# A change to a kernel

A Trainium2 kernel in raw Bass. Each change is traced through the code before it is run; then its result is given, and at the end why.

## The inputs

The reference program's inputs, by name, type and shape:

~~~text
x: float32 [4, 1024, 512]
cond_64: float32 [4, 64]
mask_BxS_bf1: bool [4, 1024]
L0_cond_g_norm: float32 [512]
L0_cond_Wq: float32 [512, 1024]
L0_cond_Wkv: float32 [512, 128]
L0_cond_q_scale: float32 [64]
L0_cond_k_scale: float32 [64]
L0_cond_null_attn_bias: float32 [16]
L0_cond_w0: float32 [1, 512]
L0_cond_b0: float32 [512]
L0_cond_g0: float32 [512]
L0_cond_w1: float32 [512, 512]
L0_cond_b1: float32 [512]
L0_cond_g1: float32 [512]
L0_cond_w2: float32 [512, 16]
L0_cond_b2: float32 [16]
L0_cond_Wout: float32 [1024, 512]
L0_cond_g_out: float32 [512]
L1_cond_wt: float32 [8, 512]
L1_cond_wg: float32 [8, 64]
L1_cond_w_gate: float32 [8, 512, 256]
L1_cond_w_up: float32 [8, 512, 256]
L1_cond_w_down: float32 [8, 256, 512]
L1_cond_sw_gate: float32 [512, 512]
L1_cond_sw_up: float32 [512, 512]
L1_cond_sw_down: float32 [512, 512]
~~~

## The kernel

This version passes the check below. Parts that the changes do not touch are left out, as marked.

~~~python
from contextlib import ExitStack
import concourse.bass as bass
from concourse import mybir
P = 128
F32 = mybir.dt.float32
F32R = mybir.dt.float32r
I32 = mybir.dt.int32
U32 = mybir.dt.uint32
ALU = mybir.AluOpType
ACT = mybir.ActivationFunctionType
AX = mybir.AxisListType
B, S, D = 4, 1024, 512
H, DH = 16, 64
KD = D // P
NT = S // P
G = 2
NG = H // G
VW = DH + 1
WQKV = H * DH + 2 * DH + H
KVC = H * DH
NE, MD, SMD = 8, 256, 512
T = B * S
NTT = T // P
NS = NTT // 2
SLOTS = 2 * NTT + NE
LN_EPS = 1e-5
NORM_EPS = 1e-12
HEAD = 40.0
LIFT = 24
# ... lines 30 to 36 left out
class Chain:
    def __init__(self, eng, sem):
        self.eng, self.sem, self.base, self.n = eng, sem, 0, 0
    def link(self, ins):
        ins.then_inc(self.sem, 1)
        self.n += 1
        self.eng.wait_ge(self.sem, self.base + self.n)
def newton(dve, ch, y, y0, v, t, f):
    ch.link(dve.tensor_tensor(t, y0, y0, ALU.mult))
    ch.link(dve.tensor_tensor(t, t, v, ALU.mult))
    ch.link(dve.tensor_scalar(t, t, -0.5 * f * f * f, 1.5 * f, ALU.mult, ALU.add))
    return dve.tensor_tensor(y, y0, t, ALU.mult)
def setup(nc, a, sb, dr, sem):
    HW = NT * D
    with ExitStack() as ctx:
        def tmp(name, shape, dt=F32):
            return ctx.enter_context(nc.sbuf_tensor(name, shape, dt))
        def psum(name, shape):
            return ctx.enter_context(nc.psum_tensor(name, shape, F32))
# ... lines 56 to 62 left out
        st = tmp("st", [P, NT, 6])
        mv = tmp("mv", [P, NT, 2])
        ve = tmp("ve", [P, NT])
        y0 = tmp("y0", [P, NT])
        nt = tmp("nt", [P, NT])
        rs = tmp("rs", [P, NT])
# ... lines 69 to 97 left out
        def _(sp):
# ... lines 99 to 116 left out
            for q in range(4):
                if q >= 2:
                    sp.wait_ge(s_flip, 8 * (q - 1))
                src = bass.AP(dr["bias"].tensor, 4 * q * (P + S), [[1, P], [P + S, 4], [1, S]])
# ... lines 121 to 123 left out
        def _(pool):
# ... lines 125 to 141 left out
                pool.tensor_tensor(wprod[:], sb["W"][:, k, 0:KVC].rearrange("p (h d) -> p h d", h=H),
                                   kn[:].unsqueeze(1).to_broadcast([P, H, DH]), ALU.mult).then_inc(s_pw, 1)
        @block.scalar
        def _(act):
# ... lines 146 to 154 left out
            for layer in range(2):
# ... lines 156 to 169 left out
                for i in range(1, 8, 2):
# ... lines 171 to 173 left out
                    k, half = i % 4, i // 4
# ... lines 175 to 182 left out
        def _(pe):
            pe.wait_ge(s_id, 2)
            for layer in range(2):
                for i in range(8):
                    k, half = i % 4, i // 4
# ... lines 188 to 222 left out
        def _(dve):
            ch = Chain(dve, s_dve)
            dve.wait_ge(s_id, 2)
            ch.link(dve.tensor_copy(sb["identr"][:], sb["ident"][:]))
            def side(c):
                if c == 0:
# ... lines 229 to 231 left out
                    dve.tensor_scalar(ss[:, 0:1], ss[:, 0:1], NORM_EPS ** 2, None, ALU.max).then_inc(s_kn, 1)
                    ch.link(dve.scalar_tensor_tensor(out=sb["kfac"][:], in0=qs[:], scalar=float(DH) ** 0.5, in1=ks[:],
                                                     op0=ALU.mult, op1=ALU.mult))
                    ch.link(dve.tensor_reduce(c2[:, 0:1], sb["kfac"][:], AX.X, ALU.max, apply_absolute_value=True))
# ... lines 236 to 240 left out
                    ch.link(dve.scalar_tensor_tensor(out=kn[:], in0=cond[:, 0:DH], scalar=ss[:, 3:4], in1=sb["kfac"][:],
                                                     op0=ALU.mult, op1=ALU.mult))
                    ch.link(dve.memset(sb["vnull"][:], 1.0))
                    ch.link(dve.tensor_copy(sb["vnull"][:, 0:DH], cond[:, DH:2 * DH]))
                if 3 <= c <= 6:
                    k = c - 3
                    dve.wait_ge(s_w, 16 * (5 + KD))
                    dve.tensor_scalar(sb["W"][:, k, 0:KVC + 2 * DH], sb["W"][:, k, 0:KVC + 2 * DH], gn[:, k:k + 1],
                                      None, ALU.mult).then_inc(s_kn, 1)
# ... lines 250 to 256 left out
                    ch.link(dve.tensor_copy(sb["maskf"][:], mask8[:]))
# ... lines 258 to 263 left out
            for layer in range(2):
# ... lines 265 to 277 left out
                dve.tensor_scalar(ve[:], mv[:, :, 1], LN_EPS, None, ALU.add).then_inc(s_var, 1)
                gain = rows["g1" if layer else "g0"]
                for c in range(NT):
                    dve.scalar_tensor_tensor(out=h[:, c, :], in0=h[:, c, :], scalar=mv[:, c, 0:1], in1=gain[:],
                                             op0=ALU.subtract, op1=ALU.mult).then_inc(s_z, 1)
                    if c == 1:
                        dve.wait_ge(s_var, layer + 1)
                        dve.wait_ge(s_y0, 2 * layer + 2)
                        newton(dve, ch, rs[:], y0[:], ve[:], nt[:], 1.0).then_inc(s_rs, 1)
                for i in range(0, 8, 2):
# ... lines 288 to 290 left out
                    k, half = i % 4, i // 4
                    dve.tensor_copy(hT[:, k, half * 512:(half + 1) * 512], pA[i % 4][:]).then_inc(s_dve2, 1)
            for k in range(KD):
                dve.wait_ge(s_pw, 1 + 2 * k)
                dve.tensor_reduce(sb["W"][:, k, KVC + 2 * DH:], wprod[:], AX.X, ALU.add).then_inc(s_pw, 1)
# ... lines 296 to 298 left out
            ch.link(dve.tensor_scalar(braw[:], pB[:].rearrange("h a n -> h (a n)"), hcol[:, 0:1], None, ALU.add))
            ch.link(dve.tensor_reduce(hcol[:, 2:3], braw[:], AX.X, ALU.max))
            ch.link(dve.tensor_tensor(hcol[:, 3:4], hcol[:, 2:3], hcol[:, 1:2], ALU.max))
            dve.tensor_scalar(hcol[:, 4:5], hcol[:, 3:4], -1.0, None, ALU.mult).then_inc(s_b, 1)
            for i in range(0, 2 * H, 2):
# ... lines 304 to 326 stand in the diff
        for n in order:
            if 0 <= i - lags[n] < count:
                steps[n](i - lags[n])
def beside(table, fill, steps):
    for name, n in table.get(fill, ()):
        steps[name](n)
def attention(nc, a, sb, dr, sem, psum):
    e = {n: sem(n) for n in EVENTS}
    e.update({n: sb[n] for n in CREDITS})
    psS, psO = psum["S"], psum["O"]
    R1, R2, xt = sb["R1"], sb["R2"], sb["xt"]
    xnT, QT, KT, V, AO, LG = (sb[n] for n in ("xnT", "QT", "KT", "V", "AO", "LG"))
# ... lines 339 to 348 stand in the diff
    E = [r1(u, 1024) for u in range(3)]
    nul, *num = [R2[:, u * NT * VW:(u + 1) * NT * VW].rearrange("p (t d) -> p t d", d=VW) for u in range(3)]
    AOT = [r1(u, 1024).rearrange("p (k t) -> p k t", t=P) for u in range(2)]
    y = [r1(u, 512, 2048) for u in range(2)]
    x1T = [R2[:, u * 512:(u + 1) * 512].rearrange("p (k t) -> p k t", t=P) for u in range(2)]
    sm = sb["small"]
    c = [0]
    def small(n):
        c[0] += n
        return sm[:, c[0] - n:c[0]]
# ... lines 359 to 397 stand in the diff
        @block.gpsimd
        def _(pool):
            with pool.Fori(0, B) as b:
                def queries(gi):
                    for q in range(2):
                        pool.wait_ge(e["qhi_made"], gi * 2 + (q + 1))
                        pool.tensor_tensor(qst[:, :, 1, :], qn, qst[:, :, 0, :].bitcast(F32), ALU.subtract).then_inc(e["qst_made"], 1)
                def group(g, more):
                    gi = b * NG + g
                    m0 = pool.snap(gi * G)
                    def null_part(hh):
# ... lines 409 to 411 left out
                        pool.tensor_tensor(nul, pn[:, :, hh:hh + 1].to_broadcast([P, NT, VW]),
                                           sb["vnull"][:].unsqueeze(1).to_broadcast([P, NT, VW]), ALU.mult)\
                            .then_inc(e["nul_made"], 1)
                    def scale(hh):
                        dst = AO[:, :, bass.ds((g * G + hh) * DH, DH)]
                        pool.wait_ge(e["rec_made"], m0 + (hh + 1))
# ... lines 418 to 428 left out
                    group(p2 * 2, True)
                    group(p2 * 2 + 1, True)
                group(NG - 2, True)
                group(NG - 1, False)
# ... lines 433 to 465 stand in the diff
                    m2 = act.snap(gi * 4)
                    ch = Chain(act, sa[1])
                    ch.base = gi * CH_G_A
                    def sqq(q):
                        act.wait_ge(e["q_made"], m + (q + 1))
# ... lines 471 to 473 left out
                    def yqs(q):
# ... lines 475 to 477 left out
                        act.activation(yq[:, w], lq[:, w], ACT.Exp, scale=-0.5).then_inc(e["yq_made"], 1)
                    def hi(q):
                        act.wait_ge(e["qn_made"], m + (q + 1))
                        act.wait_ge(e["qT_made"], m2 + (2 * q + 2))
                        act.activation(qst[:, :, 0, :], qn, ACT.Copy).then_inc(e["qhi_made"], 1)
# ... lines 483 to 488 left out
                def group(g, par, more):
                    gi = b * NG + g
                    f0 = act.snap(gi * (G * NF))
                    steps = steps_of(gi + 1, 1 - par) if more else None
                    act.wait_ge(e["nz_made"], gi + 1)
                    act.activation(pe_, pz, ACT.Exp, bias=sb["negc"][:]).then_inc(e["nexp_made"], 1)
                    for f in range(G * NF):
                        n = fill_width(f % NF)
                        act.wait_ge(e["s_made"], f0 + (f + 1))
                        act.wait_ge(e["pv_made"], f0 + max(f, 2))
                        act.activation(E[f % 3][:, 0:n], psS[f % 2][:].rearrange("p a n -> p (a n)")[:, 0:n], ACT.Exp,
                                       bias=sb["negc"][:]).then_inc(e["exp_made"], 1)
# ... lines 501 to 507 stand in the diff
                    group(p2 * 2 + 1, 1, True)
                group(NG - 2, 0, True)
                group(NG - 1, 1, False)
                chD = Chain(act, sa[2])
                chD.base = b * CH_D_A
                def cpa(t):
                    act.wait_ge(e["aT_made"], n0 + (t + 3))
                    act.wait_ge(e["y_made"], n0 + (t + 1))
                    act.activation(AOT[t % 2][:, 0:4, :].rearrange("p k t -> p (k t)"), psS[t % 2][:, 0, :], ACT.Copy)\
                        .then_inc(e["aTa_copied"], 1)
                def y0d(t):
                    act.wait_ge(e["var2_ready"], n0 + (t + 1))
                    chD.link(act.activation(lv[:, t:t + 1], ve[:, t:t + 1], ACT.Ln))
                    act.activation(y0[:, t:t + 1], lv[:, t:t + 1], ACT.Exp, scale=-0.5).then_inc(e["y02_ready"], 1)
                def x1Tc(t):
                    act.wait_ge(e["x1T_made"], n0 + (t + 3))
# ... lines 524 to 560 stand in the diff
                    def Q(t):
                        q, i = t // 4, t % 4
                        if i == 0:
                            pe.wait_ge(e["qTa_copied"], m + (q + 1))
                            pe.wait_ge(e["qTv_copied"], m + (q + 1))
# ... lines 566 to 568 left out
                        if i == 3:
                            ins.then_inc(e["q_made"], 1)
                    def TQ(n):
                        q, half = n // 2, n % 2
# ... lines 573 to 583 left out
                def group(g, par, more):
# ... lines 585 to 587 left out
                    steps = steps_of(gi + 1, g + 1) if more else None
                    pe.wait_ge(e["qTa_copied"], m0 + 4)
                    pe.wait_ge(e["qTv_copied"], m0 + 4)
                    def scores(f):
                        hh, k = f // NF, f % NF
                        pe.wait_ge(e["exp_made"], f0 + (f + 1))
                        for j, c0 in FILLS[k]:
                            w, at = width(j), 0
                            while at < w:
                                m = min(w - at, 512 - (c0 + at) % 512)
                                bank, off = (c0 + at) // 512, (c0 + at) % 512
# ... lines 599 to 603 left out
                        ins.then_inc(e["s_made"], 1)
# ... lines 605 to 616 left out
                    for f in range(G * NF + 2):
                        if f < G * NF:
                            scores(f)
                        if more:
                            beside(PE_Q, f, steps)
# ... lines 622 to 629 stand in the diff
                    group(p2 * 2, 0, True)
                    group(p2 * 2 + 1, 1, True)
                group(NG - 2, 0, True)
                group(NG - 1, 1, False)
                pe.wait_ge(e["ao_made"], b * H + (H + 2))
                def TA(t):
                    pe.wait_ge(e["aTa_copied"], n0 + (t + 1))
                    pe.wait_ge(e["aTv_copied"], n0 + (t + 1))
                    for k in range(8):
                        ins = pe.transpose(psS[t % 2][:, k // 4, (k % 4) * P:(k % 4 + 1) * P],
                                           AO[:, t, k * P:(k + 1) * P], ident[:])
                    ins.then_inc(e["aT_made"], 1)
                def Y(t):
# ... lines 643 to 655 stand in the diff
                    ins.then_inc(e["x1T_made"], 1)
                def lg(t):
                    pe.wait_ge(e["x1T_copied"], n0 + (t + 3))
                    for k in range(KD):
                        ins = pe.matmul(psO[t % 2][:, 1, 0:NE], x1T[t % 2][:, k, :], sb["wtT"][:, k, :],
                                        start=(k == 0), stop=(k == KD - 1))
                    ins.then_inc(e["lg_made"], 1)
# ... lines 663 to 710 stand in the diff
                    cg = Chain(dve, sv[1])
                    cg.base = gi * CH_G_V
                    def red(q):
                        w = slice(q * 8, q * 8 + 8)
                        dve.wait_ge(e["sq_made"], m + (q + 1))
                        cg.link(dve.tensor_reduce(ssq[:, w], qn, AX.X, ALU.add))
                        dve.tensor_scalar(ssq[:, w], ssq[:, w], NORM_EPS ** 2, None, ALU.max).then_inc(e["ssq_made"], 1)
# ... lines 718 to 731 left out
                def group(g, par, more):
# ... lines 733 to 735 left out
                    steps = steps_of(gi + 1, 1 - par) if more else None
                    dve.tensor_tensor(pz, snull[:, :, bass.ds(g * G, G)], rq.rearrange("p (t h) -> p t h", h=G),
                                      ALU.mult).then_inc(e["nz_made"], 1)
# ... lines 739 to 747 left out
                    def total(hh):
                        u = hh % 2
                        dve.wait_ge(e["pv_made"], f0 + (hh * NF + NF + 2))
                        dve.wait_ge(e["nul_made"], m0 + (hh + 1))
# ... lines 752 to 758 left out
                        dve.reciprocal(rec[u].unsqueeze(2), num[u][:, :, DH:VW]).then_inc(e["rec_made"], 1)
                    for f in range(G * NF):
                        weigh(f)
                        if f == 0:
                            dve.wait_ge(e["nexp_made"], gi + 1)
                            dve.tensor_tensor(pn, pe_, sb["enull"][:, bass.ds(g * G, G)].unsqueeze(1)
                                              .to_broadcast([P, NT, G]), ALU.mult).then_inc(e["pn_made"], 1)
                        if f == NF:
                            total(0)
                        if more:
# ... lines 769 to 775 stand in the diff
                    group(p2 * 2 + 1, 1, True)
                group(NG - 2, 0, True)
                group(NG - 1, 1, False)
                cd = Chain(dve, sv[2])
                cd.base = b * CH_D_V
                def cpa(t):
                    dve.wait_ge(e["aT_made"], n0 + (t + 3))
                    dve.wait_ge(e["y_made"], n0 + (t + 1))
                    dve.tensor_copy(AOT[t % 2][:, 4:8, :].rearrange("p k t -> p (k t)"), psS[t % 2][:, 1, :])\
                        .then_inc(e["aTv_copied"], 1)
                def std(t):
                    u = t % 2
                    dve.wait_ge(e["y_made"], n0 + (t + 3))
# ... lines 789 to 791 left out
                    dve.tensor_scalar(ve[:, t:t + 1], mv[u][:, 1:2], LN_EPS, None, ALU.add).then_inc(e["var2_ready"], 1)
                def nrm(t):
                    u = t % 2
                    dve.wait_ge(e["var2_ready"], n0 + (t + 1))
                    dve.wait_ge(e["y02_ready"], n0 + (t + 1))
                    cd.link(newton(dve, cd, rs[:, t:t + 1], y0[:, t:t + 1], ve[:, t:t + 1], nt[:, t:t + 1], 1.0))
                    dve.wait_ge(e[f"x1_stored{u}"], b * 64 + 16 * (t // 2 + 1))
# ... lines 799 to 813 stand in the diff
    head = -(-deep // unroll) * unroll
    def round_(i, r):
        for n in order:
            if isinstance(i, int) and not 0 <= i - lags[n] < count:
# ... lines 818 to 826 left out
def value(eng, x):
    return x if isinstance(x, int) else eng.snap(x)
MOE_CREDITS = dict(xT_made=2, xT_copied=2, g_used=2, hT_made=2, h_copied=1, dn_made=2, yo_made=4, noted=1)
def experts(nc, a, sb, dr, sem, out):
    LG = sb["LG"]
    with ExitStack() as ctx:
        def tile(name, shape, dt=F32):
            return ctx.enter_context(nc.sbuf_tensor("m_" + name, shape, dt))
        def psum(name):
            return ctx.enter_context(nc.psum_tensor("m_" + name, [P, 512], F32))
# ... lines 837 to 840 left out
        ident = tile("ident", [P, P])
        upper = tile("upper", [P, P])
        ones = tile("ones", [P, P])
        xr = tile("xr", [P, 4, D])
# ... lines 845 to 850 left out
        xe = tile("xe", [P, 2, D])
# ... lines 852 to 871 left out
        first = tile("first", [P, NE])
# ... lines 873 to 880 left out
        c = {n: sem("m_" + n) for n in MOE_CREDITS}
# ... lines 882 to 884 left out
        e = {n: sem("m_" + n) for n in names}
        x_in, q_in, z_in = ([sem(f"m_{n}_in{i}") for i in range(4)] for n in "xqz")
        scat = [sem(f"m_scat{i}") for i in range(4)]
        y_st = [sem(f"m_y_st{i}") for i in range(2)]
        s_in = [sem(f"m_s_in{i}") for i in range(2)]
        y_out = [sem(f"m_y_out{i}") for i in range(2)]
        b_in = [sem(f"m_b_in{i}") for i in range(4)]
        g_in = [sem(f"m_g_in{i}") for i in range(4)]
        o_out = [sem(f"m_o_out{i}") for i in range(4)]
# ... lines 894 to 896 left out
        x1, base, xs, ys, o = dr["x1"], dr["base"], dr["xs"], dr["ys"], out
        LAG = dict(load=0, scat=0, T=0, xTc=0, gu=1, tl=1, lh=1, T2=2, hTc=2, dn=3, yc=3, store=4, gind=0, tot=3)
        @block.sync
        def _(sp):
# ... lines 901 to 903 left out
            def load(i, r):
                src, src2 = rows(x1, i), rows(x1, i + NS)
                n, m = value(sp, (i - r) * 16), value(sp, i + 1)
                if not isinstance(n, int) or n > 0:
                    sp.wait_ge(scat[r], n)
                sp.dma_start(xq[:, r, :], src2).then_inc(q_in[r], 16)
                sp.wait_ge(c["yo_made"], m)
                sp.dma_start(xr[:, r, :], src).then_inc(x_in[r], 16)
# ... lines 912 to 919 left out
            def loads(i, r):
                src = rows(xs, i)
                n = value(sp, i + (NS + 1))
                sp.wait_ge(c["xT_made"], n)
                sp.dma_start(xe[:, r % 2, :], src).then_inc(s_in[r % 2], 16)
# ... lines 925 to 932 left out
            def last_loads(i, r):
                src, src2 = rows(x1, i + NS), rows(base, i)
# ... lines 935 to 953 left out
        def _(pool):
# ... lines 955 to 1003 left out
        def _(act):
            act.wait_ge(e["rv"], 2)
            act.activation(z[:], z[:], ACT.Exp, scale=0.5).then_inc(e["ez"], 1)
            def stages(off, count, unroll, shared):
                n = SMD if shared else MD
                def xTc(i, r):
                    act.wait_ge(c["xT_made"], i + (off + 3))
                    act.wait_ge(c["g_used"], i + (off + 1))
                    act.activation(xT[:, r % 2].rearrange("p k t -> p (k t)"), psA[r % 2][:], ACT.Copy)\
                        .then_inc(c["xT_copied"], 1)
# ... lines 1014 to 1021 left out
                steps = dict(xTc=xTc, tl=tls)
# ... lines 1023 to 1031 left out
        def _(pe):
# ... lines 1033 to 1040 left out
            def stages(off, count, unroll, shared):
                kh = (SMD if shared else MD) // P
                def T(i, r):
# ... lines 1044 to 1091 left out
        def _(dve):
# ... lines 1093 to 1114 left out
            dve.tensor_tensor(cnt[:], o1[:], o2[:], ALU.add).then_inc(e["cnt_made"], 1)
# ... lines 1116 to 1144 left out
            def stages(off, count, unroll, shared):
# ... lines 1146 to 1161 left out
                def lhs(i, r):
# ... lines 1163 to 1168 left out
                    dve.tensor_tensor(lh[:, u, 0:n], up, lh[:, u, 0:n], ALU.mult).then_inc(c["g_used"], 1)
# ... lines 1170 to 1174 left out
                def add(i, r):
# ... lines 1176 to 1178 left out
                    dve.tensor_tensor(yo[:, r % 2, :], psY[:], xr[:, r, :], ALU.add).then_inc(c["yo_made"], 1)
                def weighted(x, y, w, half, whole, i):
                    dve.scalar_tensor_tensor(out=x, in0=y[0], scalar=w[:, 0:1], in1=x, op0=ALU.mult, op1=ALU.add)\
                       .then_inc(e[half], 1)
                    dve.wait_ge(e[half], i + 1)
# ... lines 1184 to 1196 left out
                steps = dict(lh=lhs, hTc=hTc)
# ... lines 1198 to 1211 left out
def build(nc, a, out):
    with ExitStack() as ctx:
        def sem(name):
            return ctx.enter_context(nc.semaphore(name))
        sb = {n: sem(n) for n in CREDITS}
        dr = dict(bias=nc.dram_tensor("bias_rows", (H, P + S), F32, kind="Internal").ap(),
                  enull=nc.dram_tensor("enull_row", (H,), F32, kind="Internal").ap(),
                  x1=nc.dram_tensor("x1_rows", (T, D), F32, kind="Internal").ap(),
                  base=nc.dram_tensor("base_rows", (T, D), F32, kind="Internal").ap(),
                  xs=nc.dram_tensor("sorted_rows", (SLOTS * P, D), F32, kind="Internal").ap(),
# ... lines 1222 to 1228 stand in the diff
            tile("ident", [P, P])
            tile("identr", [P, P], F32R)
            tile("EB", [P, H, S])
            tile("W", [P, KD, WQKV])
            tile("Wo", [P, 8, D])
# ... lines 1234 to 1238 left out
            tile("kfac", [P, DH])
            tile("maskf", [P, NTT])
            tile("glog", [P, B, NE])
            setup(nc, a, sb, dr, sem)
            tile("xnT", [P, KD, S])
            tile("QT", [P, 2, G, S], F32R)
            tile("KT", [P, 2, S], F32R)
            tile("V", [P, NT, VW])
            tile("AO", [P, NT, H * DH])
            tile("R1", [P, 3584])
# ... lines 1249 to 1255 stand in the diff
def kernel(**inputs):
    import numpy as np
    import concourse.bacc as bacc
    from concourse.bass_utils import run_bass_kernel_spmd
    nc = bacc.Bacc("TRN2", target_bir_lowering=False, num_devices=1)
# ... lines 1261 to 1271 left out
~~~

## The check

Each version is built for the chip and then run in the instruction-level simulator with its race detector on. The run must end, and the outputs must be finite and agree with the reference within bounds. A version can fail by a data race, a semaphore race, a deadlock, NaN or inf, wrong values, a read of memory that it has not written, or a refusal by the build. The simulator fills memory that was never written with NaN and refuses most reads of bytes that still belong to an earlier tile.

## Change 1, to the kernel above

~~~diff
--- before.py
+++ after.py
@@ -304,23 +304,24 @@
                 dve.wait_ge(s_flip, i + 1)
                 dve.tensor_copy(sb["EB"][:, i // 2, 0:512], pA[i % 4][:]).then_inc(s_half[0], 1)
 CREDITS = {n: 2 for n in (
-    "x_used", "xT_made", "xT_copied", "kv_used", "kT_made", "kT_copied",
+    "x_used",
     "qst_made", "qT_made", "qTa_copied", "qTv_copied",
     "exp_made", "pv_made", "num_made", "ao_made",
     "aT_made", "aTa_copied", "aTv_copied", "y_made", "x1T_made", "x1T_copied", "lg_made", "lg_used")}
 CREDITS.update(x1_stored0=16, x1_stored1=16)
-EVENTS = ("var_ready", "y0_ready", "kv_made", "ssk_made", "ssk_clamped", "yk_ready", "kst_made",
+EVENTS = ("var_ready", "y0_ready", "kv_made", "kv_copied", "ksq_made", "ssk_clamped", "yk_ready", "kst_made",
           "q_made", "sq_made", "qn_made", "p_made", "ssq_made", "yq_made", "qhi_made", "nz_made", "nexp_made", "pn_made",
-          "s_made", "rec_made", "nul_made", "var2_ready", "y02_ready", "x_in0", "x_in1", "filled")
-A_LAG = dict(stats=0, y0=0, xn=1, T=1, xTc=1, kv=2, sq=2, ck=3, yk=3, k=4, kT=4, kTc=5)
+          "s_made", "rec_made", "nul_made", "var2_ready", "y02_ready", "x_in0", "x_in1", "filled",
+          "xa_in0", "xa_in1", "xn_made", "xT_made", "xT_copied", "v_made", "kT_made", "kT_copied")
 PE_Q = {0: [("Q", 0), ("Q", 1)], 1: [("Q", 2), ("Q", 3)], 2: [("Q", 4)], 3: [("Q", 5)], 4: [("Q", 6), ("Q", 7)],
         5: [("T", 0)], 7: [("T", 1)], 9: [("T", 2)], 11: [("T", 3)]}
 ACT_Q = {1: [("sq", 0)], 2: [("y", 0)], 3: [("hi", 0)], 5: [("cp", 0), ("sq", 1)], 6: [("y", 1)], 7: [("hi", 1)],
          9: [("cp", 1)]}
 DVE_Q = {1: [("red", 0)], 2: [("qn", 0)], 5: [("red", 1)], 6: [("qn", 1)], 7: [("cp", 0)], 9: [("cp", 1)]}
-D_LAG = dict(TA=0, cp=1, Y=1, st=2, y0=2, nrm=3, T1=3, x1Tc=4, lg=4, lgc=5)
-CH_A_V, CH_G_V, CH_D_V = 96, 10, 64
-CH_A_A, CH_G_A, CH_D_A = 16, 2, 8
+A_LAG = dict(T=0, kv=1)
+D_LAG = dict(xs=0, xv=1, xe=1, xr=2, TA=0, cp=1, Y=1, st=2, y0=2, nrm=3, T1=3, x1Tc=4, lg=4, lgc=5)
+CH_S_V, CH_A_V, CH_G_V, CH_D_V = 6, 9, 10, 64
+CH_S_A, CH_A_A, CH_G_A, CH_D_A = 1, 1, 2, 8
 def skewed(steps, lags, count):
     order = sorted(steps, key=lambda n: -lags[n])
     for i in range(count + max(lags.values())):
@@ -339,10 +340,13 @@
     ident = sb["ident"]
     def r1(n, size, base=0):
         return R1[:, base + n * size:base + (n + 1) * size]
-    xn = [r1(u, D) for u in range(2)]
-    knr = [r1(u, DH, 2 * D) for u in range(2)]
-    ksq = [r1(u, DH, 2 * D + 2 * DH) for u in range(2)]
-    kst = [sb["parts"][:, u * 4 * DH:(u + 1) * 4 * DH].rearrange("p (s r d) -> p s r d", s=2, r=2) for u in range(2)]
+    xin = xnT[:].rearrange("p k s -> p (k s)").rearrange("p (t n) -> p t n", n=D)
+    xn = [r1(u, D) for u in range(6)] + [xt[:, u, :] for u in range(2)]
+    knr = R2[:, 0:NT * DH].rearrange("p (t d) -> p t d", d=DH)
+    ksq = R2[:, NT * DH:2 * NT * DH].rearrange("p (t d) -> p t d", d=DH)
+    KVW = 2 * DH + H
+    kvs = R1[:, 0:NT * KVW].rearrange("p (t n) -> p t n", n=KVW)
+    kst = sb["parts"][:].rearrange("p (t s r d) -> p t s r d", s=2, r=2, d=DH)
     qst = sb["parts"][:].rearrange("p (n s d) -> p n s d", s=2, d=DH)
     identr = sb["identr"]
     qn = R1[:, 3072:3584].rearrange("p (n d) -> p n d", d=DH)
@@ -359,39 +363,56 @@
     st = [small(6) for _ in range(2)]
     mv = [small(2) for _ in range(2)]
     ve, lv, y0, rs, nt = (small(NT) for _ in range(5))
+    xst, xmv = small(6 * NT), small(2 * NT)
+    xve, xlv, xy0, xrs = (small(NT) for _ in range(4))
     ssk, ssc, lk, yk, rk = (small(NT) for _ in range(5))
     ssq, lq, yq, rq = (small(NT * G) for _ in range(4))
     nq, idle = small(8), small(1)
     rec = [small(8) for _ in range(2)]
     pz, pe_, pn = (small(NT * G).rearrange("p (t h) -> p t h", h=G) for _ in range(3))
     snull = small(NT * H).rearrange("p (t h) -> p t h", h=H)
-    sv, sa = [sem("dve_" + n) for n in "agd"], [sem("act_" + n) for n in "agd"]
+    sv, sa = [sem("dve_" + n) for n in "agds"], [sem("act_" + n) for n in "agds"]
+    kv_banks = (psO[0][:, 0], psO[0][:, 1], psS[1][:, 1])
+    def xtp(t):
+        return (psS[0][:, 0], psS[0][:, 1], psS[1][:, 0])[t % 3]
+    def ktp(pair):
+        return psS[pair // 2][:, pair % 2]
     block_ctx = nc.Block()
     with block_ctx as block:
         @block.sync
         def _(sp):
-            with sp.Fori(0, B) as b:
-                def load(t, m):
-                    n = sp.snap(b * 16 + (m + 1))
+            def load_batch(b, after):
+                for h in range(2):
+                    src = a["x"][bass.ds(b, 1), 4 * h * P:(4 * h + 4) * P, :].rearrange("a (t p) n -> p (a t) n", p=P)
+                    if after is not None and h == 0:
+                        sp.wait_ge(e["q_made"], after)
+                    sp.dma_start(xin[:, 4 * h:4 * h + 4, :], src).then_inc(e[f"xa_in{h}"], 16)
+            def batch(b, more):
+                def load(t):
+                    n = value(sp, b * NT + (t + 1 if t >= 2 else NT))
                     src = a["x"][bass.ds(b, 1), t * P:(t + 1) * P, :].rearrange("a p n -> (a p) n")
-                    sp.wait_ge(e["x_used"], n)
+                    sp.wait_ge(e["x_used" if t >= 2 else "xT_made"], n)
                     sp.dma_start(xt[:, t % 2, :], src).then_inc(e[f"x_in{t % 2}"], 16)
                 def store(t):
-                    n = sp.snap(b * 16 + (8 + t + 3))
+                    n = value(sp, b * NT + (t + 3))
                     dst = dr["x1"][bass.ds(b * S + t * P, P), :]
                     sp.wait_ge(e["x_used"], n)
                     sp.dma_start(dst, y[t % 2]).then_inc(e[f"x1_stored{t % 2}"], 16)
-                for t in range(NT):
-                    load(t, t)
-                load(0, 8)
-                load(1, 9)
+                load(0)
+                load(1)
                 n = SLOTS // B * P
                 sp.dma_start(dr["xs"][bass.ds(b * n, n), :].rearrange("r d -> (r d)").rearrange("(n p f) -> p n f", p=P, f=P),
                              sb["zero"][:].unsqueeze(1).to_broadcast([P, n * D // (P * P), P])).then_inc(e["filled"], 16)
+                if more:
+                    load_batch(b + 1, value(sp, (b + 1) * (NG * 2)))
                 for t in range(NT):
                     store(t)
                     if t + 2 < NT:
-                        load(t + 2, 8 + t + 2)
+                        load(t + 2)
+            load_batch(0, None)
+            with sp.Fori(0, B - 1) as b:
+                batch(b, True)
+            batch(B - 1, False)
             for u in range(2):
                 sp.wait_ge(e[f"x1_stored{u}"], 16 + 16 * B * NT // 2)
             sp.wait_ge(e["filled"], 16 * B)
@@ -433,33 +454,34 @@
         @block.scalar
         def _(act):
             act.preload_act_table_set("natural_log_exp_and_others")
-            with act.Fori(0, B) as b:
-                n0 = act.snap(b * NT)
+            def deviations(b):
+                ch = Chain(act, sa[3])
+                ch.base = b * CH_S_A
+                act.wait_ge(e["var_ready"], b + 1)
+                ch.link(act.activation(xlv, xve, ACT.Ln))
+                act.activation(xy0, xlv, ACT.Exp, scale=-0.5).then_inc(e["y0_ready"], 1)
+                assert ch.n == CH_S_A, ch.n
+            def batch(b, more):
+                n0 = value(act, b * NT)
                 chA = Chain(act, sa[0])
                 chA.base = b * CH_A_A
-                def y0s(t):
-                    act.wait_ge(e["var_ready"], n0 + (t + 1))
-                    chA.link(act.activation(lv[:, t:t + 1], ve[:, t:t + 1], ACT.Ln))
-                    act.activation(y0[:, t:t + 1], lv[:, t:t + 1], ACT.Exp, scale=-0.5).then_inc(e["y0_ready"], 1)
                 def xTc(t):
-                    act.wait_ge(e["xT_made"], n0 + (t + 3))
-                    act.activation(xnT[:, :, t * P:(t + 1) * P],
-                                   psS[t % 2][:, 0, :].rearrange("p (k t) -> p k t", t=P), ACT.Copy)\
+                    act.wait_ge(e["xT_made"], n0 + (t + 1))
+                    if t == 0:
+                        act.wait_ge(e["xn_made"], n0 + NT)
+                    act.activation(xnT[:, :, t * P:(t + 1) * P], xtp(t).rearrange("p (k t) -> p k t", t=P), ACT.Copy)\
                         .then_inc(e["xT_copied"], 1)
-                def sqk(t):
-                    act.wait_ge(e["kv_made"], n0 + (t + 1))
-                    act.activation(ksq[t % 2], psS[t % 2][:, 1, 0:DH], ACT.Square, accum_out=ssk[:, t:t + 1])\
-                        .then_inc(e["ssk_made"], 1)
-                def yks(t):
-                    act.wait_ge(e["ssk_clamped"], n0 + (t + 1))
-                    chA.link(act.activation(lk[:, t:t + 1], ssc[:, t:t + 1], ACT.Ln, scale=float(2 ** LIFT)))
-                    act.activation(yk[:, t:t + 1], lk[:, t:t + 1], ACT.Exp, scale=-0.5).then_inc(e["yk_ready"], 1)
-                def kTc(t):
-                    act.wait_ge(e["kT_made"], n0 + (t + 3))
-                    act.activation(KT[:, :, t * P:(t + 1) * P],
-                                   psO[t % 2][:, 0, 0:256].rearrange("p (s t) -> p s t", t=P), ACT.Copy)\
-                        .then_inc(e["kT_copied"], 1)
-                skewed(dict(y0=y0s, xTc=xTc, sq=sqk, yk=yks, kTc=kTc), A_LAG, NT)
+                def kTc(pair):
+                    act.wait_ge(e["kT_made"], b * 4 + (pair + 1))
+                    act.activation(KT[:, :, 2 * pair * P:(2 * pair + 2) * P],
+                                   ktp(pair).rearrange("p (s t) -> p s t", s=2), ACT.Copy).then_inc(e["kT_copied"], 1)
+                for t in range(NT):
+                    xTc(t)
+                act.wait_ge(e["kv_copied"], b + 1)
+                act.activation(ksq, kvs[:, :, 0:DH], ACT.Square).then_inc(e["ksq_made"], 1)
+                act.wait_ge(e["ssk_clamped"], b + 1)
+                chA.link(act.activation(lk, ssc, ACT.Ln, scale=float(2 ** LIFT)))
+                act.activation(yk, lk, ACT.Exp, scale=-0.5).then_inc(e["yk_ready"], 1)
                 assert chA.n == CH_A_A, chA.n
                 def steps_of(gi, par):
                     m = act.snap(gi * 2)
@@ -501,7 +523,13 @@
                         if more:
                             beside(ACT_Q, f, steps)
                 first = steps_of(b * NG, 0)
-                for n, q in (("sq", 0), ("y", 0), ("hi", 0), ("sq", 1), ("cp", 0), ("y", 1), ("hi", 1), ("cp", 1)):
+                first["sq"](0)
+                kTc(0)
+                kTc(1)
+                first["y"](0)
+                kTc(2)
+                kTc(3)
+                for n, q in (("hi", 0), ("sq", 1), ("cp", 0), ("y", 1), ("hi", 1), ("cp", 1)):
                     first[n](q)
                 with act.Fori(0, NG // 2 - 1) as p2:
                     group(p2 * 2, 0, True)
@@ -524,37 +552,45 @@
                     act.wait_ge(e["lg_made"], n0 + (t + 1))
                     act.activation(x1T[t % 2].rearrange("p k t -> p (k t)"), psO[t % 2][:, 1, :], ACT.Copy)\
                         .then_inc(e["x1T_copied"], 1)
-                skewed(dict(cp=cpa, y0=y0d, x1Tc=x1Tc), D_LAG, NT)
+                def xe(t):
+                    if t == NT - 1:
+                        deviations(b + 1)
+                steps = dict(cp=cpa, y0=y0d, x1Tc=x1Tc)
+                if more:
+                    steps["xe"] = xe
+                skewed(steps, D_LAG, NT)
                 assert chD.n == CH_D_A, chD.n
+            deviations(0)
+            with act.Fori(0, B - 1) as b:
+                batch(b, True)
+            batch(B - 1, False)
         @block.tensor
         def _(pe):
             W, Wo = sb["W"], sb["Wo"]
             with pe.Fori(0, B) as b:
                 n0 = pe.snap(b * NT)
-                xb = pe.snap(b * 16)
                 def T(t):
-                    pe.wait_ge(e["x_used"], xb + (t + 3))
+                    pe.wait_ge(e["xn_made"], n0 + (t + 1))
+                    if t >= 3:
+                        pe.wait_ge(e["xT_copied"], n0 + (t - 2))
+                    for k in range(KD):
+                        ins = pe.transpose(xtp(t)[:, k * P:(k + 1) * P], xn[t][:, k * P:(k + 1) * P], ident[:])
+                    ins.then_inc(e["xT_made"], 1)
+                def kv(t):
                     pe.wait_ge(e["xT_copied"], n0 + (t + 1))
                     for k in range(KD):
-                        ins = pe.transpose(psS[t % 2][:, 0, k * P:(k + 1) * P], xn[t % 2][:, k * P:(k + 1) * P], ident[:])
-                    ins.then_inc(e["xT_made"], 1)
-                def kv(t):
-                    pe.wait_ge(e["xT_copied"], n0 + (t + 3))
-                    pe.wait_ge(e["kv_used"], n0 + (t + 1))
-                    for k in range(KD):
-                        ins = pe.matmul(psS[t % 2][:, 1, 0:2 * DH + H], xnT[:, k, t * P:(t + 1) * P], W[:, k, KVC:],
+                        ins = pe.matmul(kv_banks[t // 3][:, t % 3 * KVW:(t % 3 + 1) * KVW], xnT[:, k, t * P:(t + 1) * P], W[:, k, KVC:],
                                         start=(k == 0), stop=(k == KD - 1))
                     ins.then_inc(e["kv_made"], 1)
-                def kT(t):
-                    pe.wait_ge(e["kst_made"], n0 + (t + 1))
-                    pe.wait_ge(e["kT_copied"], n0 + (t + 1))
-                    for s in range(2):
-                        ins = pe.matmul(psO[t % 2][:, 0, s * P:(s + 1) * P],
-                                        kst[t % 2][:, s].rearrange("p r d -> p (r d)"), identr[:], start=True, stop=True)
+                def kT(pair):
+                    if pair % 2 == 0:
+                        pe.wait_ge(e["kst_made"], b * 2 + (pair // 2 + 1))
+                    for t in range(2 * pair, 2 * pair + 2):
+                        for s in range(2):
+                            ins = pe.matmul(ktp(pair)[:, (2 * s + t % 2) * P:(2 * s + t % 2 + 1) * P],
+                                            kst[:, t % 4, s].rearrange("p r d -> p (r d)"), identr[:], start=True, stop=True)
                     ins.then_inc(e["kT_made"], 1)
-                skewed(dict(T=T, kv=kv, kT=kT), A_LAG, NT)
-                pe.wait_ge(e["kv_used"], n0 + (NT + 2))
-                pe.wait_ge(e["kT_copied"], n0 + (NT + 2))
+                skewed(dict(T=T, kv=kv), A_LAG, NT)
                 def steps_of(gi, g):
                     m = pe.snap(gi * 2)
                     cols = bass.ds(g * (G * DH), G * DH)
@@ -622,8 +658,13 @@
                         if f >= 2:
                             values(f - 2)
                 first = steps_of(b * NG, 0)
-                for t in range(NT):
-                    first["Q"](t)
+                for half in range(2):
+                    for t in range(4 * half, 4 * half + 4):
+                        first["Q"](t)
+                    kT(2 * half)
+                    kT(2 * half + 1)
+                pe.wait_ge(e["kT_copied"], b * 4 + 4)
+                pe.wait_ge(e["v_made"], b + 1)
                 for n in range(4):
                     first["T"](n)
                 with pe.Fori(0, NG // 2 - 1) as p2:
@@ -643,13 +684,13 @@
                     pe.wait_ge(e["aTa_copied"], n0 + (t + 3))
                     pe.wait_ge(e["aTv_copied"], n0 + (t + 3))
                     if t >= 2:
-                        pe.wait_ge(e["x_used"], xb + (8 + t + 1))
+                        pe.wait_ge(e["x_used"], n0 + (t + 1))
                     for k in range(8):
                         ins = pe.matmul(psO[t % 2][:, 0, :], AOT[t % 2][:, k, :], Wo[:, k, :],
                                         start=(k == 0), stop=(k == 7))
                     ins.then_inc(e["y_made"], 1)
                 def T1(t):
-                    pe.wait_ge(e["x_used"], xb + (8 + t + 3))
+                    pe.wait_ge(e["x_used"], n0 + (t + 3))
                     pe.wait_ge(e["lg_used"], n0 + (t + 1))
                     for k in range(KD):
                         ins = pe.transpose(psO[t % 2][:, 1, k * P:(k + 1) * P], y[t % 2][:, k * P:(k + 1) * P], ident[:])
@@ -663,48 +704,57 @@
                 skewed(dict(TA=TA, Y=Y, T1=T1, lg=lg), D_LAG, NT)
         @block.vector
         def _(dve):
-            with dve.Fori(0, B) as b:
-                n0 = dve.snap(b * NT)
+            def x_stats(b, t):
+                if t % 4 == 0:
+                    dve.wait_ge(e[f"xa_in{t // 4}"], (b + 1) * 16)
+                return dve.bn_stats(xst[:, 6 * t:6 * t + 6], xin[:, t, :])
+            def x_variance(b, ch, last):
+                ch.link(last)
+                dve.memset(idle, 0.0)
+                for t in range(NT):
+                    ins = dve.bn_aggr(xmv[:, 2 * t:2 * t + 2], xst[:, 6 * t:6 * t + 6])
+                ch.link(ins)
+                dve.tensor_scalar(xve, xmv.rearrange("p (t m) -> p t m", m=2)[:, :, 1], LN_EPS, None, ALU.add)\
+                    .then_inc(e["var_ready"], 1)
+            def x_scale(b, ch):
+                dve.wait_ge(e["var_ready"], b + 1)
+                dve.wait_ge(e["y0_ready"], b + 1)
+                ch.link(newton(dve, ch, xrs, xy0, xve, nt, 1.0))
+                assert ch.n == CH_S_V, ch.n
+            def batch(b, more):
+                n0 = value(dve, b * NT)
                 ch = Chain(dve, sv[0])
                 ch.base = b * CH_A_V
-                def stats(t):
-                    u = t % 2
-                    dve.wait_ge(e[f"x_in{u}"], b * 128 + 16 * (t // 2 + 1))
-                    ch.link(dve.bn_stats(st[u], xt[:, u, :]))
-                    dve.memset(idle, 0.0)
-                    ch.link(dve.bn_aggr(mv[u], st[u]))
-                    dve.tensor_scalar(ve[:, t:t + 1], mv[u][:, 1:2], LN_EPS, None, ALU.add).then_inc(e["var_ready"], 1)
-                def xns(t):
-                    u = t % 2
-                    dve.wait_ge(e["var_ready"], n0 + (t + 1))
-                    dve.wait_ge(e["y0_ready"], n0 + (t + 1))
-                    ch.link(newton(dve, ch, rs[:, t:t + 1], y0[:, t:t + 1], ve[:, t:t + 1], nt[:, t:t + 1], 1.0))
-                    dve.wait_ge(e["xT_made"], n0 + (t + 1))
-                    dve.tensor_scalar(xn[u], xt[:, u, :], mv[u][:, 0:1], rs[:, t:t + 1], ALU.subtract, ALU.mult)\
-                        .then_inc(e["x_used"], 1)
-                def ck(t):
-                    dve.wait_ge(e["ssk_made"], n0 + (t + 1))
-                    dve.tensor_scalar(ssc[:, t:t + 1], ssk[:, t:t + 1], NORM_EPS ** 2, None, ALU.max)\
-                        .then_inc(e["ssk_clamped"], 1)
-                def kst_(t):
-                    u = t % 2
-                    pkv = psS[u][:, 1, :]
-                    mask = sb["maskf"][:, bass.ds(n0 + t, 1)]
-                    dve.wait_ge(e["ssk_clamped"], n0 + (t + 1))
-                    dve.wait_ge(e["yk_ready"], n0 + (t + 1))
-                    ch.link(newton(dve, ch, rk[:, t:t + 1], yk[:, t:t + 1], ssc[:, t:t + 1], nt[:, t:t + 1],
-                                   float(2 ** (LIFT // 2))))
-                    ch.link(dve.scalar_tensor_tensor(out=knr[u], in0=pkv[:, 0:DH], scalar=rk[:, t:t + 1],
-                                                     in1=sb["kfac"][:], op0=ALU.mult, op1=ALU.mult))
-                    kb = knr[u].unsqueeze(1).to_broadcast([P, 2, DH])
-                    dve.wait_ge(e["kT_made"], n0 + (t + 1))
-                    ch.link(dve.tensor_copy(kst[u][:, 0], kb))
-                    dve.tensor_tensor(kst[u][:, 1], kb, kst[u][:, 0].bitcast(F32), ALU.subtract).then_inc(e["kst_made"], 1)
-                    dve.tensor_scalar(V[:, t, 0:DH], pkv[:, DH:2 * DH], mask, None, ALU.mult)
-                    dve.tensor_copy(V[:, t, DH:VW], mask)
-                    dve.tensor_copy(snull[:, t, :], pkv[:, 2 * DH:2 * DH + H]).then_inc(e["kv_used"], 1)
-                skewed(dict(stats=stats, xn=xns, ck=ck, k=kst_), A_LAG, NT)
-                assert ch.n == CH_A_V, ch.n
+                dve.wait_ge(e["y_made"], n0 + 2)
+                dve.wait_ge(e["x1T_made"], n0 + 2)
+                for u in range(2):
+                    dve.wait_ge(e[f"x1_stored{u}"], b * 64 + 16)
+                for t in range(NT):
+                    dve.tensor_scalar(xn[t], xin[:, t, :], xmv[:, 2 * t:2 * t + 1], xrs[:, t:t + 1], ALU.subtract, ALU.mult)\
+                        .then_inc(e["xn_made"], 1)
+                for i, bank in enumerate(kv_banks):
+                    t0, t1 = 3 * i, min(3 * i + 3, NT)
+                    dve.wait_ge(e["kv_made"], n0 + t1)
+                    ins = dve.tensor_copy(kvs[:, t0:t1, :], bank[:, 0:(t1 - t0) * KVW].rearrange("p (t n) -> p t n", n=KVW))
+                ins.then_inc(e["kv_copied"], 1)
+                dve.wait_ge(e["ksq_made"], b + 1)
+                ch.link(dve.tensor_reduce(ssk, ksq, AX.X, ALU.add))
+                dve.tensor_scalar(ssc, ssk, NORM_EPS ** 2, None, ALU.max).then_inc(e["ssk_clamped"], 1)
+                dve.wait_ge(e["ssk_clamped"], b + 1)
+                dve.wait_ge(e["yk_ready"], b + 1)
+                ch.link(newton(dve, ch, rk, yk, ssc, nt, float(2 ** (LIFT // 2))))
+                ch.link(dve.tensor_tensor(knr, kvs[:, :, 0:DH], rk.unsqueeze(2).to_broadcast([P, NT, DH]), ALU.mult))
+                ch.link(dve.tensor_tensor(knr, knr, sb["kfac"][:].unsqueeze(1).to_broadcast([P, NT, DH]), ALU.mult))
+                def keys(half):
+                    if half:
+                        dve.wait_ge(e["kT_made"], b * 4 + 2)
+                    kh = knr[:, 4 * half:4 * half + 4, :]
+                    for r in range(2):
+                        ins = dve.tensor_copy(kst[:, :, 0, r], kh)
+                    ch.link(ins)
+                    for r in range(2):
+                        ins = dve.tensor_tensor(kst[:, :, 1, r], kh, kst[:, :, 0, r].bitcast(F32), ALU.subtract)
+                    ins.then_inc(e["kst_made"], 1)
                 def steps_of(gi, par):
                     m = dve.snap(gi * 2)
                     m2 = dve.snap(gi * 4)
@@ -769,7 +819,16 @@
                             beside(DVE_Q, f, steps)
                     total(1)
                 first = steps_of(b * NG, 0)
-                for n, q in (("red", 0), ("qn", 0), ("red", 1), ("cp", 0), ("qn", 1), ("cp", 1)):
+                keys(0)
+                mask = sb["maskf"][:, bass.ds(n0, NT)].unsqueeze(2)
+                dve.tensor_tensor(V[:, :, 0:DH], kvs[:, :, DH:2 * DH], mask.to_broadcast([P, NT, DH]), ALU.mult)
+                dve.tensor_copy(V[:, :, DH:VW], mask)
+                dve.tensor_copy(snull, kvs[:, :, 2 * DH:]).then_inc(e["v_made"], 1)
+                first["red"](0)
+                first["qn"](0)
+                keys(1)
+                assert ch.n == CH_A_V, ch.n
+                for n, q in (("red", 1), ("cp", 0), ("qn", 1), ("cp", 1)):
                     first[n](q)
                 with dve.Fori(0, NG // 2 - 1) as p2:
                     group(p2 * 2, 0, True)
@@ -799,15 +858,37 @@
                     dve.wait_ge(e["x1T_made"], n0 + (t + 1))
                     cd.link(dve.tensor_scalar(y[u], psO[u][:, 0, :], mv[u][:, 0:1], rs[:, t:t + 1], ALU.subtract, ALU.mult))
                     cd.link(dve.tensor_tensor(y[u], y[u], sb["gout"][:], ALU.mult))
-                    dve.wait_ge(e[f"x_in{u}"], b * 128 + 16 * (4 + t // 2 + 1))
+                    dve.wait_ge(e[f"x_in{u}"], b * 64 + 16 * (t // 2 + 1))
                     dve.tensor_tensor(y[u], y[u], xt[:, u, :], ALU.add).then_inc(e["x_used"], 1)
                 def lgc(t):
                     dve.wait_ge(e["lg_made"], n0 + (t + 3))
                     dve.tensor_tensor(LG[:, bass.ds(n0 + t, 1), :].rearrange("p a n -> p (a n)"), psO[t % 2][:, 1, 0:NE],
                                       sb["glog"][:, bass.ds(b, 1), :].rearrange("p a n -> p (a n)"), ALU.add)\
                         .then_inc(e["lg_used"], 1)
-                skewed(dict(cp=cpa, st=std, nrm=nrm, lgc=lgc), D_LAG, NT)
+                steps = dict(cp=cpa, st=std, nrm=nrm, lgc=lgc)
+                if more:
+                    chS = Chain(dve, sv[3])
+                    chS.base = (b + 1) * CH_S_V
+                    last = []
+                    def xs(t):
+                        last[:] = [x_stats(b + 1, t)]
+                    def xv(t):
+                        if t == NT - 1:
+                            x_variance(b + 1, chS, last[0])
+                    def xr(t):
+                        if t == NT - 1:
+                            x_scale(b + 1, chS)
+                    steps.update(xs=xs, xv=xv, xr=xr)
+                skewed(steps, D_LAG, NT)
                 assert cd.n == CH_D_V, cd.n
+            chS = Chain(dve, sv[3])
+            for t in range(NT):
+                ins = x_stats(0, t)
+            x_variance(0, chS, ins)
+            x_scale(0, chS)
+            with dve.Fori(0, B - 1) as b:
+                batch(b, True)
+            batch(B - 1, False)
 def pipelined(eng, steps, lags, count, unroll):
     order = sorted(steps, key=lambda n: -lags[n])
     deep = max(lags.values())
@@ -1222,7 +1303,7 @@
                   ys=nc.dram_tensor("expert_rows", (SLOTS * P, D), F32, kind="Internal").ap())
         sb["LG"] = ctx.enter_context(nc.sbuf_tensor("LG", [P, NTT, NE], F32))
         sb["zero"] = ctx.enter_context(nc.sbuf_tensor("zero", [P, P], F32))
-        sb["credit"] = ctx.enter_context(nc.sbuf_tensor("credit", [P, 48], F32))
+        sb["credit"] = ctx.enter_context(nc.sbuf_tensor("credit", [P, 32], F32))
         with ExitStack() as att:
             def tile(name, shape, dt=F32):
                 sb[name] = att.enter_context(nc.sbuf_tensor(name, shape, dt))
@@ -1249,7 +1330,7 @@
             tile("parts", [P, 1024], F32R)
             tile("R2", [P, 3 * NT * VW])
             tile("xt", [P, 2, D])
-            tile("small", [P, 450])
+            tile("small", [P, 457])
             psum = {n: [att.enter_context(nc.psum_tensor(f"ps{n}{i}", [P, 2, 512], F32)) for i in range(2)] for n in "SO"}
             attention(nc, a, sb, dr, sem, psum)
         experts(nc, a, sb, dr, sem, out.rearrange("b s d -> (b s) d"))
~~~

### Trace

1. The diff in order.
   - Constants: five credits become plain events or go; new events `xa_in*`, `xn_made`, `kv_copied`, `ksq_made`, `v_made`; chain lengths 6/9 on VectorE and 1/1 on ScalarE.
   - Views: `xin` aliases `xnT`; `xn` is six R1 rows plus the two `xt` rows; `knr` and `ksq` move to R2; `kvs` is R1 0..1152; `kst` is four tiles of `parts`. `small` gains the x statistics.
   - Banks: `kv_banks`, `xtp`, `ktp`.
   - SP: `load_batch`, peeled last batch, x_used rebased to 8 a batch.
   - ScalarE: `deviations`, whole-batch `ksq` and `yk`, `kTc` by pairs, peeled batch.
   - TensorE: `T`, `kv`, `kT` rewritten, `kv_used` wait removed, kT between the Q halves.
   - VectorE: x statistics for b+1 inside phase D, whole-batch key work, `keys`, peeled batch.
   - Tiles: `credit` 48 to 32 columns, `small` 450 to 457.

2. Does `small` overflow? 12+4+40+64+32+40+64+8+1+16+48+128 = 457 exactly. SBUF changes by +28 and -64 bytes, so the total shrinks. The lines that write `credit` are left out, so its width cannot be checked.

3. Chain counts. `x_variance` links 2 and `x_scale` links 3+1, giving 6. Batch: one reduce, 3+1 for newton, two knr, two keys, giving 9. ScalarE has one link in `deviations` and one for `lk`. Phase D keeps 8 x (2+4+2) = 64. Bases b*6 and (b+1)*6 agree, so no wait is skewed.

4. Rebased x_used starts at 2 and gains one per `nrm`. `store(t)` waits b*8+t+3, which is `nrm(t)`. `load(t)` for t>=2 waits b*8+t+1, which is `nrm(t-2)`. Y waits n0+t+1 and T1 n0+t+3, the same indices. x_in gains 64 a batch, and `nrm` waits `b * 64 + 16 * (t // 2 + 1)`. These close for t=0, 3 and 7.

5. Can `load(0)` overwrite `xn[6]` in `xt` too early? It waits `xT_made` at b*8+8, that is after T(7). TensorE completes its matmuls in program order, so both rows have been read. It does not wait for the x_used value, but the previous readers of `xt`, `nrm(6)` and `nrm(7)`, precede the xn writes on VectorE.

6. Does `xTc(0)` destroy `xin`? It waits `e["xn_made"], n0 + NT`, so all eight tiles have been read. `load_batch(b+1)` waits q_made at (b+1)*16, all Q of batch b, and kv precedes Q on the same queue. `x_stats(b+1,0)` waits xa_in0 at (b+2)*16, the second load when b=0. No second load of that half can be in flight meanwhile, because the next needs a later q_made, so the semaphore is not shared between two flights.

7. xn[4..5] overlap `y` (2048..3072), and xn[0..3] overlap AOT. VectorE waits y_made n0+2, x1T_made n0+2 and both x1_stored at b*64+16. With credits 2, 2 and 16 these mean every Y, T1 and store of the earlier batches. Closed.

8. Transpose banks: T(3) waits xT_copied n0+1, the copy of tile 0 out of the same bank; T(7) waits n0+5, the copy of tile 4. Prior TA data in psS: y_made n0+2 implies Y(7), which waited both copies of tile 7.

9. kv banks: 3 x 144 = 432 columns fit. Each `start` clears bits in the whole bank, as the Trainium skill says of `first_mm`, but the groups run one after another and clearing bits leaves data. `kvs` overlaps xn[0..2]: the first copy waits kv_made n0+3, and kv(2) follows T(2) on TensorE, so the overwritten rows are dead.

10. With `kv_used` gone, may Q(0) reach psO[0] while VectorE still copies it? The Q destination lines are left out. Q waits only qTa_copied and qTv_copied, which belong to earlier groups, so nothing printed orders Q after the copies of psO[0]. kv_banks take both banks of psO[0] and none of psO[1]; a Q bank in psO[1] has no such conflict. The printed lines show no collision, but this point stays open.

11. kT: psS[0][0] through psS[1][1]. kv(7) waited all xT_copied, and kst_made follows the copy out of psS[1][1]. Columns (2s+t%2)*128 end at 512, and "(s t)" with s=2 matches them. `keys(1)` waits kT_made b*4+2, so pairs 0 and 1 have read `kst`.

12. `qst` shares `parts` with `kst`. ScalarE runs kTc(3), waiting kT_made b*4+4, before hi(0); GpSimd waits qhi_made. The reuse is closed by `kTc(3)`.

13. Deadlock at the front? VectorE: keys(0), V, red(0), qn(0), keys(1). ScalarE: sq(0), kTc(0), kTc(1), y(0), kTc(2). TensorE: Q0-3, kT(0), kT(1), Q4-7, kT(2). red(0) needs sq(0); y(0) needs red(0); qn(0) needs y(0); kT(2) needs keys(1). No cycle. In phase D, ScalarE's `xe` at i=8 needs VectorE's `xv` at i=8; `xr` at i=9 needs only `xe`. VectorE at i=8 needs y0(5) from i=7. It progresses.

14. V, snull and kvs: `v_made` is waited by TensorE before the transposes and scores, so the ScalarE E writes into R1 follow the kvs reads. VectorE's later read of snull comes after cp, which waits a transpose behind `v_made`. knr in R2 is last read by keys(1), before pn_made lets GpSimd write `nul`. ksq's overwrite of x1T is behind VectorE's lgc waits and kv_copied.

15. `nt` is shared by nrm, x_scale and the key newton. Each newton ends in a link before the next begins, so order holds. xmv and xrs are rewritten late in phase D, after the xn reads. The size-1 merge "(a t)" resembles "(a p)" in the load that builds already.

16. Peeled batches pass b=3 as an int. `n0` goes through `value`, but `steps_of` still calls `act.snap(gi * 2)` and `dve.snap(gi * 2)` with gi=24, and `group(NG - 2, 0, True)` snaps an int too. Whether snap takes a plain int is not shown. That is a possible refusal, not a demonstrated one.

17. Forecast: no printed line yields a race, stall or wrong index. The riskiest new access is ScalarE's write of `xnT` over `xin`, closed by `act.wait_ge(e["xn_made"], n0 + NT)`. Residual doubt lies in the hidden Q bank, the credit width and int snaps. A pass is expected.

Verdict before the run: it passes the check (chance of passing: 66 in 100).

### Result

The version passed the check.

## Why change 1 passed

A near version failed with a data race:

~~~text
PsumBankConflict: PSUM bank conflict (core 0): DVE READ(psO0) and the earlier Activation READ(psO0) both use PSUM bank 4, partitions 0-31, and nothing orders them: the earlier instruction is Activation instruction #62 and engine DVE is only synchronized with Activation instructions through #61.
Prior Instruction I-1080 : ACT Activation wait:S[kv_made]>=R[Activation_tmp_1072] out=[dt.float32@R2_set+512:[[1560, 128], [1, 64]], dt.float32@small_set+152:[[457, 128], [1, 1]]] in=[dt.float32@psO0_set:[[1024, 128], [1, 64]], 0, 1, 0] func=ActivationFunctionType.Square  update:S[ssk_made]++1
[cut]
~~~

From that version to this one (the hunks that bear on the fault; 4 others are left out):

~~~diff
--- before.py
+++ after.py
@@ -310,5 +310,5 @@
     "aT_made", "aTa_copied", "aTv_copied", "y_made", "x1T_made", "x1T_copied", "lg_made", "lg_used")}
 CREDITS.update(x1_stored0=16, x1_stored1=16)
-EVENTS = ("var_ready", "y0_ready", "kv_made", "ssk_made", "ssk_clamped", "yk_ready", "kst_made",
+EVENTS = ("var_ready", "y0_ready", "kv_made", "kv_copied", "ksq_made", "ssk_clamped", "yk_ready", "kst_made",
           "q_made", "sq_made", "qn_made", "p_made", "ssq_made", "yq_made", "qhi_made", "nz_made", "nexp_made", "pn_made",
           "s_made", "rec_made", "nul_made", "var2_ready", "y02_ready", "x_in0", "x_in1", "filled",
@@ -343,7 +343,9 @@
     xin = xnT[:].rearrange("p k s -> p (k s)").rearrange("p (t n) -> p t n", n=D)
     xn = [r1(u, D) for u in range(6)] + [xt[:, u, :] for u in range(2)]
-    knr = [R2[:, u * DH:(u + 1) * DH] for u in range(NT)]
-    ksq = [R2[:, D + u * DH:D + (u + 1) * DH] for u in range(NT)]
-    kst = [sb["parts"][:, u * 4 * DH:(u + 1) * 4 * DH].rearrange("p (s r d) -> p s r d", s=2, r=2) for u in range(4)]
+    knr = R2[:, 0:NT * DH].rearrange("p (t d) -> p t d", d=DH)
+    ksq = R2[:, NT * DH:2 * NT * DH].rearrange("p (t d) -> p t d", d=DH)
+    KVW = 2 * DH + H
+    kvs = R1[:, 0:NT * KVW].rearrange("p (t n) -> p t n", n=KVW)
+    kst = sb["parts"][:].rearrange("p (t s r d) -> p t s r d", s=2, r=2, d=DH)
     qst = sb["parts"][:].rearrange("p (n s d) -> p n s d", s=2, d=DH)
     identr = sb["identr"]
@@ -371,12 +373,9 @@
     snull = small(NT * H).rearrange("p (t h) -> p t h", h=H)
     sv, sa = [sem("dve_" + n) for n in "agds"], [sem("act_" + n) for n in "agds"]
-    def kvp(t, a, z):
-        bank = (psO[0][:, 0], psO[0][:, 1], psS[1][:, 1])[t // 3]
-        c0 = t % 3 * (2 * DH + H)
-        return bank[:, c0 + a:c0 + z]
+    kv_banks = (psO[0][:, 0], psO[0][:, 1], psS[1][:, 1])
     def xtp(t):
         return (psS[0][:, 0], psS[0][:, 1], psS[1][:, 0])[t % 3]
-    def ktp(t):
-        return psS[0][:, t // 2 % 2, t % 2 * 2 * P:(t % 2 + 1) * 2 * P]
+    def ktp(pair):
+        return psS[pair // 2][:, pair % 2]
     block_ctx = nc.Block()
     with block_ctx as block:
@@ -473,13 +472,12 @@
                     act.activation(xnT[:, :, t * P:(t + 1) * P], xtp(t).rearrange("p (k t) -> p k t", t=P), ACT.Copy)\
                         .then_inc(e["xT_copied"], 1)
-                def sqk(t):
-                    act.wait_ge(e["kv_made"], n0 + (t + 1))
-                    act.activation(ksq[t], kvp(t, 0, DH), ACT.Square, accum_out=ssk[:, t:t + 1])\
-                        .then_inc(e["ssk_made"], 1)
-                def kTc(t):
-                    act.wait_ge(e["kT_made"], n0 + (t + 1))
-                    act.activation(KT[:, :, t * P:(t + 1) * P], ktp(t).rearrange("p (s t) -> p s t", t=P), ACT.Copy)\
-                        .then_inc(e["kT_copied"], 1)
-                skewed(dict(xTc=xTc, sq=sqk), A_LAG, NT)
+                def kTc(pair):
+                    act.wait_ge(e["kT_made"], b * 4 + (pair + 1))
+                    act.activation(KT[:, :, 2 * pair * P:(2 * pair + 2) * P],
+                                   ktp(pair).rearrange("p (s t) -> p s t", s=2), ACT.Copy).then_inc(e["kT_copied"], 1)
+                for t in range(NT):
+                    xTc(t)
+                act.wait_ge(e["kv_copied"], b + 1)
+                act.activation(ksq, kvs[:, :, 0:DH], ACT.Square).then_inc(e["ksq_made"], 1)
                 act.wait_ge(e["ssk_clamped"], b + 1)
                 chA.link(act.activation(lk, ssc, ACT.Ln, scale=float(2 ** LIFT)))
@@ -735,25 +733,27 @@
                     dve.tensor_scalar(xn[t], xin[:, t, :], xmv[:, 2 * t:2 * t + 1], xrs[:, t:t + 1], ALU.subtract, ALU.mult)\
                         .then_inc(e["xn_made"], 1)
-                for t in range(NT):
-                    mask = sb["maskf"][:, bass.ds(n0 + t, 1)]
-                    dve.wait_ge(e["kv_made"], n0 + (t + 1))
-                    dve.tensor_scalar(V[:, t, 0:DH], kvp(t, DH, 2 * DH), mask, None, ALU.mult)
-                    dve.tensor_copy(V[:, t, DH:VW], mask)
-                    ins = dve.tensor_copy(snull[:, t, :], kvp(t, 2 * DH, 2 * DH + H))
-                ins.then_inc(e["v_made"], 1)
-                dve.wait_ge(e["ssk_made"], n0 + NT)
+                for i, bank in enumerate(kv_banks):
+                    t0, t1 = 3 * i, min(3 * i + 3, NT)
+                    dve.wait_ge(e["kv_made"], n0 + t1)
+                    ins = dve.tensor_copy(kvs[:, t0:t1, :], bank[:, 0:(t1 - t0) * KVW].rearrange("p (t n) -> p t n", n=KVW))
+                ins.then_inc(e["kv_copied"], 1)
+                dve.wait_ge(e["ksq_made"], b + 1)
+                ch.link(dve.tensor_reduce(ssk, ksq, AX.X, ALU.add))
                 dve.tensor_scalar(ssc, ssk, NORM_EPS ** 2, None, ALU.max).then_inc(e["ssk_clamped"], 1)
                 dve.wait_ge(e["ssk_clamped"], b + 1)
                 dve.wait_ge(e["yk_ready"], b + 1)
                 ch.link(newton(dve, ch, rk, yk, ssc, nt, float(2 ** (LIFT // 2))))
-                def kst_(t):
-                    u = t % 4
-                    ch.link(dve.scalar_tensor_tensor(out=knr[t], in0=kvp(t, 0, DH), scalar=rk[:, t:t + 1],
-                                                     in1=sb["kfac"][:], op0=ALU.mult, op1=ALU.mult))
-                    kb = knr[t].unsqueeze(1).to_broadcast([P, 2, DH])
-                    if t >= 4:
-                        dve.wait_ge(e["kT_made"], n0 + (t - 3))
-                    ch.link(dve.tensor_copy(kst[u][:, 0], kb))
-                    dve.tensor_tensor(kst[u][:, 1], kb, kst[u][:, 0].bitcast(F32), ALU.subtract).then_inc(e["kst_made"], 1)
+                ch.link(dve.tensor_tensor(knr, kvs[:, :, 0:DH], rk.unsqueeze(2).to_broadcast([P, NT, DH]), ALU.mult))
+                ch.link(dve.tensor_tensor(knr, knr, sb["kfac"][:].unsqueeze(1).to_broadcast([P, NT, DH]), ALU.mult))
+                def keys(half):
+                    if half:
+                        dve.wait_ge(e["kT_made"], b * 4 + 2)
+                    kh = knr[:, 4 * half:4 * half + 4, :]
+                    for r in range(2):
+                        ins = dve.tensor_copy(kst[:, :, 0, r], kh)
+                    ch.link(ins)
+                    for r in range(2):
+                        ins = dve.tensor_tensor(kst[:, :, 1, r], kh, kst[:, :, 0, r].bitcast(F32), ALU.subtract)
+                    ins.then_inc(e["kst_made"], 1)
                 def steps_of(gi, par):
                     m = dve.snap(gi * 2)
@@ -820,10 +820,12 @@
                     total(1)
                 first = steps_of(b * NG, 0)
-                for t in range(4):
-                    kst_(t)
+                keys(0)
+                mask = sb["maskf"][:, bass.ds(n0, NT)].unsqueeze(2)
+                dve.tensor_tensor(V[:, :, 0:DH], kvs[:, :, DH:2 * DH], mask.to_broadcast([P, NT, DH]), ALU.mult)
+                dve.tensor_copy(V[:, :, DH:VW], mask)
+                dve.tensor_copy(snull, kvs[:, :, 2 * DH:]).then_inc(e["v_made"], 1)
                 first["red"](0)
                 first["qn"](0)
-                for t in range(4, NT):
-                    kst_(t)
+                keys(1)
                 assert ch.n == CH_A_V, ch.n
                 for n, q in (("red", 1), ("cp", 0), ("qn", 1), ("cp", 1)):
~~~

The easiest place to break is the reading of the key/value PSUM banks, because ScalarE squares the keys while VectorE needs the values from the same bank.

The near version shows it. Its `sqk` waits `kv_made` and squares `kvp(t, 0, DH)`. VectorE's loop waits the same `kv_made` and reads `kvp(t, DH, 2 * DH)`, and its `ssk_made` wait comes only after that loop. The message names Activation #62, the Square on `psO0`, against a DVE read of bank 4, with DVE synchronized only through #61. The DVE instruction is not printed; likely it is the V `tensor_scalar`. Both are reads of different columns, yet the Trainium skill's PSUM page says ScalarE-read with VectorE-read in one bank and quadrant raises a collision. The message applies that rule.

In this version VectorE alone reads the key/value results in those banks, copying them to `kvs`, and each copy waits `e["kv_made"], n0 + t1`, so TensorE's writes to that bank are finished. ScalarE's Square reads `kvs[:, :, 0:DH]` in SBUF behind `act.wait_ge(e["kv_copied"], b + 1)`. V and snull also come from `kvs`. The kernel before the change was protected differently: `kst_` waited `ssk_clamped`, which followed `ssk_made`.

On a chip. No chip run of this version is shown, and a pass in the simulator leaves that open.

The trace in hindsight. Steps 9 and 11 came nearest: step 9 followed the copies into `kvs` behind `kv_made`, and step 11 set the kT banks behind those copies. Neither asked whether ScalarE and VectorE read one bank, which is the risk the near version met, so the pass was forecast without naming its main protection.

Step 10 rested on left-out Q lines; the run reported no conflict there, but the bank stays unprinted. Step 14's claims about `cp` and `pn_made`, step 13's waits of y(0) and qn(0), step 3's two links in `std` and step 2's `credit` width also rest on left-out lines. The run settles, for this build, the `credit` width, the "(a t)" merge of step 15 and the plain-int snaps of step 16.

To carry over. When a change batches or reorders the evacuation of a PSUM bank, list every engine that reads it and find the wait between each pair, because two reads at disjoint columns of one bank and quadrant still collide.
